# A change to a kernel

A Trainium2 kernel in raw Bass. Each change is traced through the code before it is run; then its result is given, and at the end why.

## The inputs

From the reference program:

~~~python
kernel_name = 'mk_vit_tower_d1_tok_img512_r4_f4bdf6'
~~~

The reference program's inputs, by name, type and shape:

~~~text
x: float32 [128, 3, 196, 196]
L0_tok_W: float32 [128, 588]
L0_tok_b: float32 [128]
L0_tok_token: float32 [1, 128]
L0_tok_pos: float32 [197, 128]
L0_attn_lambda_real: float32 [128]
L0_attn_lambda_imag: float32 [128]
L0_attn_B: float32 [128, 128, 2]
L0_attn_C: float32 [128, 128, 2]
L0_attn_D: float32 [128]
L0_attn_log_step: float32 [128, 1]
L0_ffn_w_gating: float32 [128, 6]
L0_ffn_gamma: float32 [128]
L0_ffn_w1: float32 [6, 128, 512]
L0_ffn_w2: float32 [6, 512, 128]
~~~

## The kernel

This version passes the check below. Parts that the changes do not touch are left out, as marked.

~~~python
from contextlib import ExitStack
import concourse.bass as bass
from concourse import mybir
ALU = mybir.AluOpType
ACT = mybir.ActivationFunctionType
AX = mybir.AxisListType.X
F32 = mybir.dt.float32
F32R = mybir.dt.float32r
BF16 = mybir.dt.bfloat16
I32 = mybir.dt.int32
U32 = mybir.dt.uint32
B = 128
HID = 128
GRID = 14
IN_DIM = 3 * 14 * 14
SEQ = GRID * GRID + 1
KC = IN_DIM // 128
KT = IN_DIM - KC * 128
TQ = 4
NQ = (SEQ - 1) // TQ
U = 7
XB = 4
E = 6
FF = 512
FC = FF // 128
EPS = 1e-5
GATE_EPS = 1e-9
CAPACITY = max(min(SEQ, int(SEQ * 6.0 / E)), 4)
assert CAPACITY == SEQ and NQ % U == 0
NTOK = B * SEQ
TILE = 512
TJ = TILE // 128
REGION = NTOK + TILE
NT = (NTOK + E * (TILE - 1)) // TILE
V = 5
NT += -NT % V
LISTED = 132
RAW = HID
ROW = HID + E
NOWHERE = float(NTOK + 1000)
MAXT = (NTOK + TILE - 1) // TILE
V_LR, V_LI, V_STEP, V_D, V_B, V_TOK, V_GAMMA, V_IMG = range(8)
C_ID, C_TRI, C_WT = 0, 128, 256
C_BASE = C_WT + TQ * E
C_GRID = C_BASE + E
C_K = C_GRID + MAXT
C_END = C_K + NT
def build(nc, x_main, x_tail, w_main, w_tail, vecs, posT, b_ri, c_hp, c_ph, wg, w1, w2, consts, out):
    with ExitStack() as ctx:
        def sb(name, shape, dt=F32):
            return ctx.enter_context(nc.sbuf_tensor(name, shape, dt))
        def sem(name):
            return ctx.enter_context(nc.semaphore(name))
        def psum(name, *shape):
            return ctx.enter_context(nc.psum_tensor(name, [128, *shape], F32))
# ... lines 56 to 61 left out
        lists = nc.dram_tensor("lists", [E * REGION + TILE, LISTED], F32).ap()
        cst = sb("cst", [128, C_END])
# ... lines 64 to 122 left out
        dest = sb("dest", [128, U, TQ], U32)
        base = sb("base", [128, 2, E])
        filler = sb("filler", [128, TJ, LISTED])
        count = sb("count", [1, E])
        cmp_t = sb("cmp_t", [1, E, MAXT])
        ntile = sb("ntile", [1, E])
        one_e = sb("one_e", [1, E])
        cum = sb("cum", [1, E])
        passed = sb("passed", [1, NT, E])
        expert_f = sb("expert_f", [1, NT])
        before = sb("before", [1, NT, E])
        before_f = sb("before_f", [1, NT])
        start_f = sb("start_f", [1, 3, NT])
        start_i = sb("start_i", [1, NT], I32)
        weights_f = sb("weights_f", [1, NT])
        weights_i = sb("weights_i", [1, NT], I32)
        base_i = sb("base_i", [1, E], I32)
        raw = sb("raw", [128, 2, FF])
        w1_full = sb("w1_full", [128, FF])
        w_all = sb("w_all", [128, E, 4, FF], F32R)
        patches = xm[:].rearrange("p u c n -> p (u c n)")
        used = [0]
        def in_patches(n, pattern, **sizes):
            used[0] += n
            assert used[0] <= XB * KC * TQ * B
            return patches[:, used[0] - n:used[0]].rearrange(pattern, **sizes)
        lt = in_patches(V * TJ * LISTED, "p (v j c) -> p v j c", v=V, j=TJ)
        xn = in_patches(TJ * HID, "p (j c) -> p j c", j=TJ)
        full = in_patches(FC * TILE, "p (c s) -> p c s", c=FC)
        y_t = u_b[:].rearrange("p t b -> p (t b)")
        res = in_patches(V * TJ * HID, "p (v j c) -> p v j c", v=V, j=TJ)
        w_t = sb("w_t", [128, 3, 4, FC, 128], F32R)
        xn_t = sb("xn_t", [128, 2, TILE], F32R)
        hidden = sb("hidden", [128, 2, FC, TILE], F32R)
        place_i = sb("place_i", [128, V, TJ], U32)
        consts_landed, vec_landed, w_landed = sem("consts_landed"), sem("vec_landed"), sem("w_landed")
        bc_landed = sem("bc_landed")
        pool_passed, dve_passed = sem("pool_passed"), sem("dve_passed")
        memsets_done, setup_dve, setup_act, setup_pe, setup_chain = (
            sem("memsets_done"), sem("setup_dve"), sem("setup_act"), sem("setup_pe"), sem("setup_chain"))
        x_landed = [sem(f"x_landed{q}") for q in range(U)]
        h_summed, h_copied = sem("h_summed"), sem("h_copied")
        hb_ready, moments1, stats1_parts = sem("hb_ready"), sem("moments1"), sem("stats1_parts")
        ve1_ready, nm1_ready, rs1_ready, norm1 = sem("ve1_ready"), sem("nm1_ready"), sem("rs1_ready"), sem("norm1")
# ... lines 167 to 179 left out
        den_ready, den1_ready, gate_ready = sem("den_ready"), sem("den1_ready"), sem("gate_ready")
        rank_ready, place_ready, base_ready, at_ready, destf_ready, dest_ready = (
            sem("rank_ready"), sem("place_ready"), sem("base_ready"), sem("at_ready"), sem("destf_ready"),
            sem("dest_ready"))
        listed = [sem(f"listed{q}") for q in range(U)]
        rows_left = sem("rows_left")
        plan_step, plan_ready, filled = sem("plan_step"), sem("plan_ready"), sem("filled")
        raw_landed = sem("raw_landed")
        w_high, w_low = sem("w_high"), sem("w_low")
# ... lines 189 to 198 left out
        def wait(eng, s, value):
            if not (isinstance(value, int) and value <= 0):
                eng.wait_ge(s, value)
        def exists(m):
            return not isinstance(m, int) or 0 <= m <= NQ
        def steps_of(m):
            return 1 if isinstance(m, int) and m == 0 else TQ
        def last_t(m):
            return TQ * m + 1
        HSLOT = [0, 1, 0, 1, 0, 1, 2]
        XSLOT = [0, 1, 2, 0, 1, 2, 3]
        SLOT3 = [0, 1, 0, 1, 2]
        def for_tiles(eng, step):
            for v in range(V):
                step(v, v)
            with eng.Fori(1, NT // V - 1) as i:
                first = i * V
                for v in range(V):
                    step(first + v, v, i)
            for v in range(V):
                step(NT - V + v, v)
        def for_steps(eng, step):
            for q in range(U):
                step(q + 1, q)
            with eng.Fori(1, NQ // U) as i:
                first = i * U
                for q in range(U):
                    step(first + (q + 1), q)
            for m in range(NQ + 1, NQ + 6):
                step(m, (m - 1) % U)
        def slot(q, lag):
            return (q - lag) % U
        @block.sync
        def _(sp):
            def load(m, q):
                wait(sp, h_summed, m - 3)
                ix = m - 1
                sp.dma_start(xm[:, XSLOT[q], :, :], x_main[ix] if isinstance(m, int) else
                             x_main[bass.ds(ix, 1)].rearrange("o p c n -> (o p) c n")).then_inc(x_landed[q], 16)
                sp.dma_start(xt[:, XSLOT[q], :], x_tail[ix] if isinstance(m, int) else
                             x_tail[bass.ds(ix, 1)].rearrange("o p n -> (o p) n")).then_inc(x_landed[q], 16)
            def load_expert(e):
                wait(sp, w_low, e)
                sp.dma_start(raw[:, 0, :], w1[e]).then_inc(raw_landed, 16)
                sp.dma_start(raw[:, 1, :], w2[e].rearrange("(p c) d -> p (c d)", c=FC)).then_inc(raw_landed, 16)
            sp.dma_start(pos[:], posT).then_inc(w_landed, 16)
            sp.dma_start(wg_sb[:], wg).then_inc(w_landed, 16)
            sp.dma_start(wm[:], w_main).then_inc(w_landed, 16)
            sp.dma_start(wt[:], w_tail).then_inc(w_landed, 16)
            sp.dma_start(chp[:], c_hp).then_inc(w_landed, 16)
            sp.dma_start(cst[:], consts).then_inc(consts_landed, 16)
            for q in range(U):
                load(q + 1, q)
                if 1 <= q <= E:
                    load_expert(q - 1)
            with sp.Fori(1, NQ // U) as i:
                first = sp.snap(i * U)
                for q in range(U):
                    load(first + (q + 1), q)
            def at(k):
                return slice(k, k + 1) if isinstance(k, int) else bass.ds(k, 1)
            def weights_of(k):
                start = sp.value_load(weights_i[0:1, at(k)], min_val=0, max_val=(E - 1) * 4 * FF)
                return w_all[:].rearrange("p e s f -> p (e s f)").bitcast(F32)[:, bass.ds(start, 4 * FF)]
            def load_weights(v, w_from):
                sp.dma_start(w_t[:, SLOT3[v]].rearrange("p s c f -> p (s c f)").bitcast(F32), w_from)\
                    .then_inc(w_tile_landed[v], 16)
            def rows_of(k):
                return lists[bass.ds(sp.value_load(start_i[0:1, at(k)], min_val=0, max_val=E * REGION), TILE), :]
            def load_rows(v, rows_from):
                sp.dma_start(lt[:, v, :, :], rows_from.rearrange("(j p) c -> p j c", p=128))\
                    .then_inc(tile_landed[v], 16)
            sp.wait_ge(plan_ready, 1)
            for e in range(E):
                end = sp.value_load(base_i[0:1, e:e + 1], min_val=e * REGION, max_val=e * REGION + NTOK)
                sp.dma_start(lists[bass.ds(end, TILE), :].rearrange("(j p) c -> p j c", p=128), filler[:])\
                    .then_inc(filled, 16)
            sp.dma_start(lists[E * REGION:E * REGION + TILE, :].rearrange("(j p) c -> p j c", p=128), filler[:])\
                .then_inc(filled, 16)
            sp.wait_ge(w_low, E)
            for k in range(2):
                load_weights(k, weights_of(k))
            sp.wait_ge(filled, 16 * (E + 1))
            for q in range(U):
                sp.wait_ge(listed[q], 16 * TQ * (NQ // U) + (16 if q == U - 1 else 0))
            for k in range(2):
                load_rows(k, rows_of(k))
            def load_tile(k, v, i=0):
                if not (isinstance(k, int) and k < 2):
                    w_from = weights_of(k)
                if not (isinstance(k, int) and k >= NT - 2):
                    rows_from = rows_of(k + 2)
                if not (isinstance(k, int) and k < 2):
                    sp.wait_ge(down_done, (k - 1) * FC)
                    load_weights(v, w_from)
                if not (isinstance(k, int) and k >= NT - 2):
                    wait(sp, combined, k + (3 - V))
                    load_rows((v + 2) % V, rows_from)
            for_tiles(sp, load_tile)
            for v in range(V):
                sp.wait_ge(stored[v], 16 * TJ * (NT // V))
        @block.tensor
        def _(pe):
# ... lines 302 to 305 left out
            def setup_operands():
                pe.wait_ge(setup_dve, 1)
                for c in range(2):
                    last = pe.transpose(ps_o[0][:, c * 128:(c + 1) * 128], bbar[:, c, :], ident)
                last.then_inc(setup_pe, 1)
                for c in range(2):
                    last = pe.matmul(ps_o[1][:, c * 64:c * 64 + E], chp[:, c, :], rhs_v[:, HID:ROW],
                                     start=True, stop=True)
                last.then_inc(setup_pe, 1)
# ... lines 315 to 329 left out
            def ranks(m):
                d = m - 4
                pe.wait_ge(chosen_ready, m - 3)
                wait(pe, base_ready, m - 4)
                n = steps_of(d)
                if n == TQ:
# ... lines 336 to 347 left out
            def step(m, q):
                a, b = m - 1, m - 2
                if exists(a):
                    pe.wait_ge(h_copied, m)
                    wait(pe, u_ready, m - 1)
                    for t in range(steps_of(a)):
                        last = pe.transpose(ps_ht[:, t * 128:(t + 1) * 128], h_t[:, HSLOT[slot(q, 1)], t, :], ident)
                    last.then_inc(hb_ready, 1)
                if exists(m):
                    pe.wait_ge(x_landed[q], 32 if isinstance(m, int) else 32 + x_iter(m, q))
                    for c in range(KC):
                        pe.matmul(ps_h[:], wm[:, c, :], xm[:, XSLOT[q], c, :], start=(c == 0), stop=False)
                        if c == 0 and exists(m - 4):
                            ranks(m)
                    pe.matmul(ps_h[:], wt[:], xt[:, XSLOT[q], :], start=False, stop=True).then_inc(h_summed, 1)
                elif exists(m - 4):
                    ranks(m)
                if isinstance(m, int) and m == 1:
                    setup_operands()
                if exists(b):
                    outputs(m, q, range(min(2, steps_of(b))))
                if exists(a):
                    pe.wait_ge(u_ready, m)
                    wait(pe, v_ready, m - 1)
                    for t in range(steps_of(a)):
                        last = pe.transpose(ps_ut[:, t * 128:(t + 1) * 128], u_b[:, t, :], ident)
                    last.then_inc(ut_ready, 1)
                if exists(b):
                    outputs(m, q, range(2, steps_of(b)))
                if exists(a):
                    pe.wait_ge(ut_high, m)
                    if isinstance(m, int) and m == 1:
                        pe.wait_ge(setup_dve, 2)
                    if exists(b):
                        pe.wait_ge(state_done, last_t(b))
                    n = steps_of(a) * B
                    for part in range(2):
                        for c in range(2):
                            pe.matmul(ps_bu[:, c, 0:n], bt[:, part, c, :], u_t[:, 0, 0:n], start=(part == 0), stop=False)
                    pe.wait_ge(ut_low, m)
                    for c in range(2):
                        last = pe.matmul(ps_bu[:, c, 0:n], bt[:, 0, c, :], u_t[:, 1, 0:n], start=False, stop=True)
                    last.then_inc(bu_ready, 1)
            iters = [None]
            def x_iter(m, q):
                return iters[0]
# ... lines 394 to 400 left out
            for m in range(NQ + 1, NQ + 6):
                step(m, (m - 1) % U)
            def split_product(out_ap, stationary, moving, start, stop, low_part, count):
                (wh, wl), (xh, xl) = stationary, moving
                pe.matmul(out_ap, wh, xh, start=start, stop=False)
                pe.matmul(out_ap, wl, xh, start=False, stop=False)
                pe.wait_ge(low_part, count)
                return pe.matmul(out_ap, wh, xl, start=False, stop=stop)
            def turn(k):
                pe.wait_ge(xn_ready, k + 1)
                wait(pe, xtl_ready, k)
                wait(pe, combined, k - 2)
                for j in range(TJ):
                    last = pe.transpose(ps_xt[:, j * 128:(j + 1) * 128], xn[:, j, :], ident)
                last.then_inc(xt_ready, 1)
            def back(k):
                pe.wait_ge(yt_copied, k + 1)
                if isinstance(k, int) and k == NT - 1:
                    pe.wait_ge(combined, k)
                for j in range(TJ):
                    last = pe.transpose(ps_y[:, j * 128:(j + 1) * 128], y_t[:, j * 128:(j + 1) * 128], ident)
                last.then_inc(y_ready, 1)
            def tile(k, v, i=None):
                w = w_t[:, SLOT3[v]]
                pe.wait_ge(w_tile_landed[v], (16 if k < V else 16 * (NT // V)) if i is None else i * 16 + 16)
                y = ps_yt[SLOT3[v]]
                pe.wait_ge(xth_ready, k + 1)
                for c in range(FC):
                    wait(pe, gelu_done, k * FC + (c + 1 - FC))
                    split_product(ps_g[c], (w[:, 0, c, :], w[:, 1, c, :]), (xn_t[:, 0, :], xn_t[:, 1, :]),
                                  True, True, xtl_ready, k + 1).then_inc(up_ready, 1)
                    if c == 0 and not (isinstance(k, int) and k < 2):
                        back(k - 2)
                if not (isinstance(k, int) and k == NT - 1):
                    turn(k + 1)
                wait(pe, yt_copied, k - 1)
                for c in range(FC):
                    pe.wait_ge(high_done, k * FC + (c + 1))
                    split_product(y[:], (w[:, 2, c, :], w[:, 3, c, :]), (hidden[:, 0, c, :], hidden[:, 1, c, :]),
                                  c == 0, c == FC - 1, low_done, k * FC + (c + 1)).then_inc(down_done, 1)
            turn(0)
            for_tiles(pe, tile)
# ... lines 443 to 445 left out
        def _(act):
            act.dma_start(vec[:], vecs).then_inc(vec_landed, 16)
            act.dma_start(bri[:], b_ri).then_inc(bc_landed, 16)
            act.dma_start(rhs_s[:, :, 0:HID], c_ph).then_inc(bc_landed, 16)
            act.wait_ge(memsets_done, 1)
            act.activation(warm[:], zeros[:, 0:1], ACT.Exp)
            act.wait_ge(vec_landed, 16)
            act.activation(lam[:, 0:1], vec[:, V_STEP:V_STEP + 1], ACT.Exp).then_inc(setup_act, 1)
            act.wait_ge(setup_act, 1)
            act.activation(lam[:, 1:2], vec[:, V_LR:V_LR + 1], ACT.Exp, scale=lam[:, 0:1]).then_inc(setup_act, 1)
            act.wait_ge(plan_step, 1)
            act.activation(lam[:, 8:10], lam[:, 6:8], ACT.Sin).then_inc(setup_act, 1)
            act.wait_ge(plan_step, 2)
            act.activation(h_t[:, HSLOT[U - 1], 0, :], zeros[:], ACT.Identity, bias=lam[:, 20:21]).then_inc(h_copied, 1)
            def high_parts(e):
                act.wait_ge(raw_landed, 32 * (e + 1))
                wait(act, w_low, e)
                src = raw[:, 0, :].rearrange("d (p c) -> d c p", c=FC)
                gamma = vec[:, V_GAMMA:V_GAMMA + 1]
                act.activation(w1_full[:].rearrange("d (c p) -> d c p", c=FC), src, ACT.Copy, scale=gamma)
                act.activation(w_all[:, e, 0, :].rearrange("d (c p) -> d c p", c=FC), src, ACT.Copy, scale=gamma)
                act.activation(w_all[:, e, 2, :], raw[:, 1, :], ACT.Copy).then_inc(w_high, 1)
            def step(m, q):
                a, b, d = m - 1, m - 2, m - 4
                if exists(a):
                    act.wait_ge(norm1, m)
                    act.wait_ge(hb_ready, m)
                    wait(act, ut_ready, m - 1)
                    for t in range(steps_of(a)):
                        last = act.activation(u_b[:, t, :], ps_ht[:, t * 128:(t + 1) * 128], ACT.Identity,
                                              bias=nmr1[:, t:t + 1], scale=rs1[:, t:t + 1])
                    last.then_inc(u_ready, 1)
                if exists(m):
                    act.wait_ge(h_summed, m)
                    wait(act, v_ready, m - 1)
                    for t in range(TQ):
                        col = TQ * (m - 1) + (t + 1)
                        bias = pos[:, col:col + 1] if isinstance(m, int) else pos[:, bass.ds(col, 1)]
                        last = act.activation(h_t[:, HSLOT[q], t, :], ps_h[:, t * 128:(t + 1) * 128], ACT.Identity,
                                              bias=bias)
                    last.then_inc(h_copied, 1)
                if exists(a):
                    act.wait_ge(ut_ready, m)
                    wait(act, bu_ready, m - 1)
                    n = steps_of(a) * B
                    act.activation(u_t[:, 0, 0:n], ps_ut[:, 0:n], ACT.Copy).then_inc(ut_high, 1)
                if exists(d):
                    n = steps_of(d)
                    act.wait_ge(scaled_ready, m - 3)
                    wait(act, gate_ready, m - 4)
                    act.activation(expd[:, 0:n, :], scaled[:, 0:n, :], ACT.Exp).then_inc(exp_ready, 1)
                if exists(b):
                    act.wait_ge(out_ready, m - 1)
                    qs = slot(q, 2)
                    wait(act, rows_left, m - 7)
                    n = steps_of(b)
                    for g in range((n + 1) // 2):
                        w = min(2, n - 2 * g)
                        last = act.activation(rows[:, qs, 2 * g:2 * g + w, :],
                                              ps_o[g][:, 0:w * ROW].rearrange("p (t c) -> p t c", t=w), ACT.Copy)
                    last.then_inc(row_copied, 1)
                if isinstance(m, int) and 1 <= m <= E:
                    high_parts(m - 1)
            for q in range(U):
                step(q + 1, q)
            with act.Fori(1, NQ // U) as i:
                first = i * U
                for q in range(U):
                    step(first + (q + 1), q)
            for m in range(NQ + 1, NQ + 6):
                step(m, (m - 1) % U)
            def turned_high(k):
                act.wait_ge(xt_ready, k + 1)
                wait(act, up_ready, k * FC)
                act.activation(xn_t[:, 0, :], ps_xt[:], ACT.Copy).then_inc(xth_ready, 1)
            def copy_y(k, v):
                act.wait_ge(down_done, k * FC + FC)
                wait(act, y_ready, k)
                act.activation(y_t, ps_yt[SLOT3[v]][:], ACT.Copy).then_inc(yt_copied, 1)
            def tile(k, v, i=None):
                for c in range(FC):
                    act.wait_ge(up_ready, k * FC + (c + 1))
                    wait(act, down_done, k * FC + (c + 1 - FC))
                    act.activation(hidden[:, 0, c, :], ps_g[c], ACT.Gelu).then_inc(high_done, 1)
                    act.activation(full[:, c, :], ps_g[c], ACT.Gelu).then_inc(gelu_done, 1)
                if not (isinstance(k, int) and k == NT - 1):
                    turned_high(k + 1)
                if not (isinstance(k, int) and k == 0):
                    copy_y(k - 1, (v - 1) % V)
            act.activation(warm[:], zeros[:, 0:1], ACT.Gelu)
# ... lines 536 to 539 left out
        def _(dve):
# ... lines 541 to 550 left out
            chain = [0]
            def link(ins):
                chain[0] += 1
                ins.then_inc(setup_chain, 1)
                dve.wait_ge(setup_chain, chain[0])
            def col(n):
                return lam[:, n:n + 1]
            def tt(o, x, y, op):
                return dve.tensor_tensor(o, x, y, op)
# ... lines 560 to 568 left out
            link(dve.tensor_scalar(col(6), col(5), 3.1415925, -3.1415925, ALU.min, ALU.max))
            dve.tensor_scalar(col(7), col(6), 0.5, None, ALU.mult).then_inc(plan_step, 1)
            lr, li = vec[:, V_LR:V_LR + 1], vec[:, V_LI:V_LI + 1]
            link(tt(col(16), lr, lr, ALU.mult))
# ... lines 573 to 575 left out
            link(tt(col(20), vec[:, V_TOK:V_TOK + 1], pos[:, 0:1], ALU.add))
            dve.tensor_scalar(pos[:, 1:SEQ], pos[:, 1:SEQ], vec[:, V_B:V_B + 1], None, ALU.add).then_inc(plan_step, 1)
            dve.wait_ge(setup_act, 3)
            tt(col(13), col(1), col(8), ALU.mult)
# ... lines 580 to 588 left out
            link(dve.scalar_tensor_tensor(out=col(19), in0=col(13), scalar=lr, in1=col(19), op0=ALU.mult,
                                          op1=ALU.subtract))
            link(tt(col(19), col(19), col(17), ALU.mult))
            dve.wait_ge(bc_landed, 32)
            dve.tensor_scalar(col(21), col(19), -1.0, None, ALU.mult)
            dve.tensor_scalar(bbar[:, 0, :], bri[:, 0, :], col(18), None, ALU.mult)
            link(dve.tensor_scalar(bbar[:, 1, :], bri[:, 1, :], col(18), None, ALU.mult))
            dve.scalar_tensor_tensor(out=bbar[:, 0, :], in0=bri[:, 1, :], scalar=col(21), in1=bbar[:, 0, :],
                                     op0=ALU.mult, op1=ALU.add)
# ... lines 598 to 600 left out
            dve.wait_ge(consts_landed, 16)
            tt(rhs_v[:, HID:ROW], wg_sb[:], ps_rank[:, 0:E], ALU.subtract)
            dve.tensor_copy(rhs_v[:, 0:HID], ident)
            dve.tensor_copy(tri[:], cst[:, C_TRI:C_TRI + 128])
            dve.tensor_copy(base[:, 0, :], cst[:, C_BASE:C_BASE + E])
            dve.tensor_scalar(rhs_s[:, 0, 0:HID], rhs_s[:, 0, 0:HID], 2.0, None, ALU.mult)
            dve.tensor_scalar(rhs_s[:, 1, 0:HID], rhs_s[:, 1, 0:HID], -2.0, None, ALU.mult).then_inc(setup_dve, 1)
            dve.wait_ge(setup_pe, 2)
            b_turned = ps_o[0][:, 0:256].rearrange("p (c h) -> p c h", c=2)
            link(dve.tensor_copy(bt[:, 0], b_turned))
            tt(bt[:, 1], b_turned, bt[:, 0].bitcast(F32), ALU.subtract)
            dve.wait_ge(setup_pe, 3)
            dve.tensor_scalar(rhs_s[:, 0, HID:ROW], ps_o[1][:, 0:E], 2.0, None, ALU.mult)
            dve.tensor_scalar(rhs_s[:, 1, HID:ROW], ps_o[1][:, 64:64 + E], -2.0, None, ALU.mult).then_inc(setup_dve, 1)
            dve.wait_ge(setup_dve, 2)
            re_l, im_l, neg_im_l = col(12), col(13), col(14)
            d_col = vec[:, V_D:V_D + 1]
            def bc_e(x, n):
                return x.rearrange("p (t o) -> p t o", o=1).broadcast_to([128, n, E])
            def step(m, q):
                a, b, c3, c4 = m - 1, m - 2, m - 3, m - 4
                if exists(a):
                    dve.wait_ge(hb_ready, m)
                    n = steps_of(a)
                    for t in range(n):
                        last = dve.bn_stats(st1[:, t, :], ps_ht[:, t * 128:(t + 1) * 128])
                    last.then_inc(stats1_parts, 1)
                if exists(a):
                    wait(dve, norm1, m - 1)
                    dve.wait_ge(stats1_parts, m)
                    dve.sem_inc(dve_passed, 1)
                    for t in range(steps_of(a)):
                        last = dve.bn_aggr(mv1[:, t, :], st1[:, t, :])
                    last.then_inc(moments1, 1)
                if exists(c4):
# ... lines 636 to 638 left out
                    def r_scaled():
                        dve.wait_ge(rs2_ready, k4)
                        dve.wait_ge(below_ready, k4)
                        tt(scaled[:, 0:n4, :], below[:, 0:n4, :], bc_e(rs2[:, 0, 0:n4], n4), ALU.mult)\
                            .then_inc(scaled_ready, 1)
                    def r_place():
                        dve.wait_ge(rank_ready, k4)
                        wait(dve, base_ready, k4 - 1)
                        tt(place[:, 0:n4, :], ps_rank[:, 0:n4 * E].rearrange("p (t e) -> p t e", e=E),
                           base[:, 0, :].rearrange("p (o e) -> p o e", o=1).broadcast_to([128, n4, E]), ALU.add)\
                            .then_inc(place_ready, 1)
                    def r_base():
                        dve.wait_ge(place_ready, k4)
                        tt(base[:, 0, :], base[:, 0, :], ps_rank[:, TQ * E:(TQ + 1) * E], ALU.add)\
                            .then_inc(base_ready, 1)
                    def r_sum():
                        dve.wait_ge(exp_ready, k4)
                        dve.tensor_reduce(exp_sum[:, 0:n4], expd[:, 0:n4, :], AX, ALU.add).then_inc(sum_ready, 1)
                    def r_others():
                        dve.scalar_tensor_tensor(out=others[:, 0:n4, :], in0=chosen[:, 0:n4, :], scalar=0.0,
                                                 in1=expd[:, 0:n4, :], op0=ALU.is_equal, op1=ALU.mult)\
                            .then_inc(others_ready, 1)
                    def r_at():
                        tt(listed_at[:, 0:n4, :], place[:, 0:n4, :], chosen[:, 0:n4, :], ALU.mult)\
                            .then_inc(at_ready, 1)
                    def r_second():
                        dve.wait_ge(others_ready, k4)
                        dve.tensor_reduce(second[:, 0:n4], others[:, 0:n4, :], AX, ALU.max).then_inc(second_ready, 1)
                    def r_destf():
                        dve.wait_ge(at_ready, k4)
                        dve.tensor_reduce(dest_f[:, 0:n4], listed_at[:, 0:n4, :], AX, ALU.add).then_inc(destf_ready, 1)
                    def r_den():
                        dve.wait_ge(sum_ready, k4)
                        dve.wait_ge(second_ready, k4)
                        dve.scalar_tensor_tensor(out=gate_den[:, 0:n4], in0=exp_sum[:, 0:n4], scalar=GATE_EPS,
                                                 in1=second[:, 0:n4], op0=ALU.mult, op1=ALU.add).then_inc(den_ready, 1)
                    def r_dest():
                        dve.wait_ge(destf_ready, k4)
                        dve.tensor_copy(dest[:, qs4, 0:n4], dest_f[:, 0:n4]).then_inc(dest_ready, 1)
                    def r_den1():
                        dve.wait_ge(den_ready, k4)
                        dve.tensor_scalar(gate_den1[:, 0:n4], gate_den[:, 0:n4], 1.0, None, ALU.add)\
                            .then_inc(den1_ready, 1)
                    def r_gate():
                        dve.wait_ge(den1_ready, k4)
                        dve.reciprocal(rows[:, qs4, 0:n4, HID + 2], gate_den1[:, 0:n4]).then_inc(gate_ready, 1)
                if exists(c3):
# ... lines 686 to 689 left out
                    def s_stats(ts):
                        if 0 in ts:
                            dve.wait_ge(row_copied, k3)
                        for t in ts:
                            last = dve.bn_stats(st2[:, t, :], rows[:, qs3, t, 0:HID])
                        if n3 - 1 in ts:
                            last.then_inc(stats2_parts, 1)
                    def s_top():
                        dve.tensor_reduce(top[:, 0:n3], row3[:, :, RAW:RAW + E], AX, ALU.max).then_inc(top_ready, 1)
                    def s_aggr():
                        for t in range(n3):
                            last = dve.bn_aggr(mv2[:, t, :], st2[:, t, :])
                        last.then_inc(moments2, 1)
                    def s_below():
                        wait(dve, scaled_ready, k3 - 1)
                        dve.wait_ge(stats2_parts, k3)
                        wait(dve, nmr2_ready, k3 - 1)
                        dve.wait_ge(top_ready, k3)
                        tt(below[:, 0:n3, :], row3[:, :, RAW:RAW + E], bc_e(top[:, 0:n3], n3), ALU.subtract)\
                            .then_inc(below_ready, 1)
                    def s_key():
                        dve.wait_ge(below_ready, k3)
                        dve.scalar_tensor_tensor(out=key[:, 0:n3, :], in0=below[:, 0:n3, :], scalar=0.0,
                                                 in1=tie_weight[:, 0:n3, :], op0=ALU.is_equal, op1=ALU.mult)\
                            .then_inc(key_ready, 1)
                    def s_keytop():
                        dve.wait_ge(key_ready, k3)
                        dve.tensor_reduce(key_top[:, 0:n3], key[:, 0:n3, :], AX, ALU.max).then_inc(keytop_ready, 1)
                    def s_chosen():
                        dve.wait_ge(keytop_ready, k3)
                        tt(chosen[:, 0:n3, :], key[:, 0:n3, :], bc_e(key_top[:, 0:n3], n3), ALU.is_equal)\
                            .then_inc(chosen_ready, 1)
                late = [r_place, r_base, r_at, r_destf, r_dest] if exists(c4) else []
                if exists(c3):
                    late += [lambda: s_stats(range(min(1, n3))), lambda: s_stats(range(1, min(2, n3))), s_top]
                if exists(b):
                    dve.wait_ge(bu_ready, m - 1)
                    wait(dve, out_ready, m - 2)
                    if isinstance(b, int) and b == 0:
                        dve.tensor_copy(states[:, TQ - 1, :, :], ps_bu[:, :, 0:B])
                        dve.tensor_copy(states[:, 0, :, :], ps_bu[:, :, 0:B]).then_inc(state_done, 1)
                    else:
                        for t in range(TQ):
                            T = last_t(b) - TQ + t
# ... lines 734 to 745 left out
                                                     in1=dd[:, 1, :], op0=ALU.mult, op1=ALU.add)\
                                .then_inc(state_done, 1)
                            if late:
                                late.pop(0)()
                for f in late:
                    f()
                if exists(c3):
                    s_stats(range(2, n3))
                if exists(a):
                    dve.wait_ge(ut_high, m)
                    n = steps_of(a) * B
                    tt(u_t[:, 1, 0:n], ps_ut[:, 0:n], u_t[:, 0, 0:n].bitcast(F32), ALU.subtract).then_inc(ut_low, 1)
                if exists(c4):
                    r_scaled()
                if exists(c3):
                    s_below()
                    s_aggr()
                    s_key()
                if exists(c4):
                    r_sum()
                    r_others()
                if isinstance(m, int) and 2 <= m < E + 2:
                    dve.wait_ge(w_high, m - 1)
                    w = w_all[:, m - 2]
                    tt(w[:, 1, :], w1_full[:], w[:, 0, :].bitcast(F32), ALU.subtract)
                    tt(w[:, 3, :], raw[:, 1, :], w[:, 2, :].bitcast(F32), ALU.subtract)\
                        .then_inc(w_low, 1)
                if exists(c3):
                    s_keytop()
                if exists(c4):
                    r_second()
                if exists(a):
                    n = steps_of(a)
                    sv = HSLOT[slot(q, 1)]
                    wait(dve, out_ready, m - 2)
                    turned = ps_ut[:, 0:n * B].rearrange("p (t b) -> p t b", t=n)
                    dve.scalar_tensor_tensor(out=v_t[:, sv, 0:n, :], in0=turned, scalar=d_col,
                                             in1=h_t[:, sv, 0:n, :], op0=ALU.mult, op1=ALU.add).then_inc(v_ready, 1)
                if exists(c4):
                    r_den()
                if exists(c3):
                    if exists(c4):
                        dve.wait_ge(rank_ready, k4)
                    s_chosen()
                if exists(c4):
                    r_den1()
                    r_gate()
            for_steps(dve, step)
            pchain = [2]
            def plink(ins):
                pchain[0] += 1
                ins.then_inc(plan_step, 1)
                dve.wait_ge(plan_step, pchain[0])
            dve.wait_ge(base_ready, NQ + 1)
            cst0 = cst[0:1, :]
            plink(tt(count[:], base[0:1, 0, :], cst0[:, C_BASE:C_BASE + E], ALU.subtract))
            plink(tt(cmp_t[:], count[:].rearrange("o (e j) -> o e j", j=1).broadcast_to([1, E, MAXT]),
                     cst0[:, C_GRID:C_GRID + MAXT].rearrange("o (e j) -> o e j", e=1).broadcast_to([1, E, MAXT]),
                     ALU.is_gt))
            plink(dve.tensor_reduce(ntile[:], cmp_t[:], AX, ALU.add))
            plink(dve.tensor_tensor_scan(cum[:], one_e[:], ntile[:], 0.0, ALU.mult, ALU.add))
            grid_k = cst0[:, C_K:C_K + NT]
            plink(tt(passed[:], grid_k.rearrange("o (k e) -> o k e", e=1).broadcast_to([1, NT, E]),
                     cum[:].rearrange("o (k e) -> o k e", k=1).broadcast_to([1, NT, E]), ALU.is_ge))
            plink(dve.tensor_reduce(expert_f[:], passed[:], AX, ALU.add))
            plink(tt(before[:], passed[:], ntile[:].rearrange("o (k e) -> o k e", k=1).broadcast_to([1, NT, E]),
                     ALU.mult))
            plink(dve.tensor_reduce(before_f[:], before[:], AX, ALU.add))
            plink(tt(start_f[:, 0, :], grid_k, before_f[:], ALU.subtract))
            plink(dve.tensor_scalar(start_f[:, 1, :], expert_f[:], float(REGION), None, ALU.mult))
            plink(dve.scalar_tensor_tensor(out=start_f[:, 2, :], in0=start_f[:, 0, :], scalar=float(TILE),
                                           in1=start_f[:, 1, :], op0=ALU.mult, op1=ALU.add))
            plink(dve.tensor_scalar(start_i[:], start_f[:, 2, :], float(E * REGION), None, ALU.min))
            plink(dve.tensor_scalar(weights_f[:], expert_f[:], float(4 * FF), None, ALU.mult))
            plink(dve.tensor_scalar(weights_i[:], weights_f[:], float((E - 1) * 4 * FF), None, ALU.min))
            dve.tensor_copy(base_i[:], base[0:1, 0, :]).then_inc(plan_ready, 1)
            def normalise(k, v, landed, parts):
                if parts[0] == 0:
                    dve.wait_ge(tile_landed[v], landed)
                    wait(dve, xt_ready, k)
                for j in parts:
                    last = dve.tensor_scalar(xn[:, j, :], lt[:, v, j, 0:HID], lt[:, v, j, HID:HID + 1],
                                             lt[:, v, j, HID + 1:HID + 2], ALU.mult, ALU.add)
                if parts[-1] == TJ - 1:
                    last.then_inc(xn_ready, 1)
            def turned_low(k):
                dve.wait_ge(xth_ready, k + 1)
                dve.tensor_tensor(xn_t[:, 1, :], ps_xt[:], xn_t[:, 0, :].bitcast(F32), ALU.subtract)\
                    .then_inc(xtl_ready, 1)
            def combine(k, v):
                wait(dve, results_left, k - 2)
                dve.tensor_copy(place_i[:, v, :], lt[:, v, :, HID + 3]).then_inc(placei_ready, 1)
                dve.wait_ge(y_ready, k + 1)
                for j in range(TJ):
                    last = dve.scalar_tensor_tensor(out=res[:, v, j, :], in0=ps_y[:, j * 128:(j + 1) * 128],
                                                    scalar=lt[:, v, j, HID + 2:HID + 3], in1=lt[:, v, j, 0:HID],
                                                    op0=ALU.mult, op1=ALU.add)
                last.then_inc(combined, 1)
            def tile(k, v, i=None):
                if not (isinstance(k, int) and k < 2):
                    combine(k - 2, (v - 2) % V)
                nv = (v + 2) % V
                landed = 16 * ((k + 2) // V + 1) if i is None else i * 16 + (16 if v + 2 < V else 32)
                for c in range(FC):
                    dve.wait_ge(gelu_done, k * FC + (c + 1))
                    dve.tensor_tensor(hidden[:, 1, c, :], full[:, c, :], hidden[:, 0, c, :].bitcast(F32),
                                      ALU.subtract).then_inc(low_done, 1)
                    if c in NORM and not (isinstance(k, int) and k >= NT - 2):
                        normalise(k + 2, nv, landed, NORM[c])
                if not (isinstance(k, int) and k == NT - 1):
                    turned_low(k + 1)
                if not (isinstance(k, int) and k >= NT - 2):
                    normalise(k + 2, nv, landed, NORM[FC])
            NORM = {1: [0], 2: [1], FC: [2, 3]}
# ... lines 860 to 866 left out
        def _(pool):
            def tt(o, x, y, op):
                return pool.tensor_tensor(o, x, y, op)
# ... lines 870 to 872 left out
            def scatter(m, q, c5):
                n = steps_of(c5)
                qs = slot(q, 5)
                pool.wait_ge(gate_ready, m - 4)
                pool.wait_ge(dest_ready, m - 4)
                pool.wait_ge(meta_ready, m - 4)
                pool.sem_inc(pool_passed, 1)
                for t in range(n):
                    pool.indirect_dma_start(
                        out=lists, out_offset=bass.IndirectOffsetOnAxis(ap=dest[:, qs, t:t + 1], axis=0),
                        in_=rows[:, qs, t, 0:LISTED], in_offset=None,
                        bounds_check=E * REGION - 1, oob_is_err=True).then_inc(listed[qs], 16)
            def factors(m, q, c4):
                n = steps_of(c4)
# ... lines 887 to 914 left out
            def step(m, q):
                a, c4, c5 = m - 1, m - 4, m - 5
                if exists(a):
                    n = steps_of(a)
                    pool.wait_ge(moments1, m)
                    wait(pool, u_ready, m - 1)
                    tt(ve1[:, 0:n], mv1[:, 0:n, 1], eps_t[:, 0:n], ALU.add).then_inc(ve1_ready, 1)
                    tt(nm1[:, 0:n], mv1[:, 0:n, 0], neg_t[:, 0:n], ALU.mult).then_inc(nm1_ready, 1)
                    pool.wait_ge(ve1_ready, m)
                    tt(rs1[:, 0:n], ve1[:, 0:n], half_t[:, 0, 0:n], ALU.pow).then_inc(rs1_ready, 1)
                    pool.wait_ge(rs1_ready, m)
                    pool.wait_ge(nm1_ready, m)
                    tt(nmr1[:, 0:n], nm1[:, 0:n], rs1[:, 0:n], ALU.mult).then_inc(norm1, 1)
                if exists(c4):
                    factors(m, q, c4)
                j = m - 6
                if exists(j):
                    qs = slot(q, 6)
                    own = 16 if qs == U - 1 else 0
                    if isinstance(m, int):
                        pool.wait_ge(listed[qs], 16 * TQ * ((j - 1) // U + 1) + own)
                    else:
                        pool.wait_ge(listed[qs], iters[0] + ((16 * TQ if q == U - 1 else 0) + own))
                    pool.sem_inc(rows_left, 1)
                if exists(c5):
                    scatter(m, q, c5)
# ... lines 941 to 950 left out
            def store_tile(k, v, i=0):
# ... lines 952 to 959 left out
                if not (isinstance(k, int) and k < 2):
                    pool.wait_ge(stored[(v - 2) % V], 16 * TJ * ((k - 2) // V + 1) if isinstance(k, int) else
                                 i * (16 * TJ) + (16 * TJ if v >= 2 else 0))
                    pool.sem_inc(results_left, 1)
            for_tiles(pool, store_tile)
def kernel(**inputs):
# ... lines 966 to 977 left out
    consts[:, C_WT:C_WT + TQ * E] = np.tile(np.arange(E, 0, -1), TQ)
# ... lines 979 to 999 left out
    for name in arrays:
        a = arrays[name] = np.ascontiguousarray(arrays[name])
        args.append(nc.dram_tensor(name, a.shape, mybir.dt.from_np(a.dtype), kind="ExternalInput").ap())
    args.append(nc.dram_tensor("out", (NTOK, HID), F32, kind="ExternalOutput").ap())
# ... lines 1004 to 1007 left out
~~~

## The check

Each version is built for the chip and then run in the instruction-level simulator with its race detector on. The run must end, and the outputs must be finite and agree with the reference within bounds. A version can fail by a data race, a semaphore race, a deadlock, NaN or inf, wrong values, a read of memory that it has not written, or a refusal by the build. The simulator fills memory that was never written with NaN and refuses most reads of bytes that still belong to an earlier tile.

## Change 1, to the kernel above

~~~diff
--- before.py
+++ after.py
@@ -137,8 +137,7 @@
         weights_f = sb("weights_f", [1, NT])
         weights_i = sb("weights_i", [1, NT], I32)
         base_i = sb("base_i", [1, E], I32)
-        raw = sb("raw", [128, 2, FF])
-        w1_full = sb("w1_full", [128, FF])
+        w1_full = sb("w1_full", [128, 2, FF])
         w_all = sb("w_all", [128, E, 4, FF], F32R)
         patches = xm[:].rearrange("p u c n -> p (u c n)")
         used = [0]
@@ -146,6 +145,8 @@
             used[0] += n
             assert used[0] <= XB * KC * TQ * B
             return patches[:, used[0] - n:used[0]].rearrange(pattern, **sizes)
+        raw = in_patches(2 * E * FF, "p (l e f) -> p l e f", l=2, e=E)
+        used[0] = 0
         lt = in_patches(V * TJ * LISTED, "p (v j c) -> p v j c", v=V, j=TJ)
         xn = in_patches(TJ * HID, "p (j c) -> p j c", j=TJ)
         full = in_patches(FC * TILE, "p (c s) -> p c s", c=FC)
@@ -237,10 +238,6 @@
                              x_main[bass.ds(ix, 1)].rearrange("o p c n -> (o p) c n")).then_inc(x_landed[q], 16)
                 sp.dma_start(xt[:, XSLOT[q], :], x_tail[ix] if isinstance(m, int) else
                              x_tail[bass.ds(ix, 1)].rearrange("o p n -> (o p) n")).then_inc(x_landed[q], 16)
-            def load_expert(e):
-                wait(sp, w_low, e)
-                sp.dma_start(raw[:, 0, :], w1[e]).then_inc(raw_landed, 16)
-                sp.dma_start(raw[:, 1, :], w2[e].rearrange("(p c) d -> p (c d)", c=FC)).then_inc(raw_landed, 16)
             sp.dma_start(pos[:], posT).then_inc(w_landed, 16)
             sp.dma_start(wg_sb[:], wg).then_inc(w_landed, 16)
             sp.dma_start(wm[:], w_main).then_inc(w_landed, 16)
@@ -249,12 +246,13 @@
             sp.dma_start(cst[:], consts).then_inc(consts_landed, 16)
             for q in range(U):
                 load(q + 1, q)
-                if 1 <= q <= E:
-                    load_expert(q - 1)
             with sp.Fori(1, NQ // U) as i:
                 first = sp.snap(i * U)
                 for q in range(U):
                     load(first + (q + 1), q)
+            sp.wait_ge(h_summed, NQ)
+            sp.dma_start(raw[:, 0], w1.rearrange("e d f -> d e f")).then_inc(raw_landed, 16)
+            sp.dma_start(raw[:, 1], w2.rearrange("e (p c) d -> p e (c d)", c=FC)).then_inc(raw_landed, 16)
             def at(k):
                 return slice(k, k + 1) if isinstance(k, int) else bass.ds(k, 1)
             def weights_of(k):
@@ -276,13 +274,13 @@
             sp.dma_start(lists[E * REGION:E * REGION + TILE, :].rearrange("(j p) c -> p j c", p=128), filler[:])\
                 .then_inc(filled, 16)
             sp.wait_ge(w_low, E)
-            for k in range(2):
-                load_weights(k, weights_of(k))
+            load_weights(0, weights_of(0))
             sp.wait_ge(filled, 16 * (E + 1))
             for q in range(U):
                 sp.wait_ge(listed[q], 16 * TQ * (NQ // U) + (16 if q == U - 1 else 0))
             for k in range(2):
                 load_rows(k, rows_of(k))
+            load_weights(1, weights_of(1))
             def load_tile(k, v, i=0):
                 if not (isinstance(k, int) and k < 2):
                     w_from = weights_of(k)
@@ -458,13 +456,13 @@
             act.wait_ge(plan_step, 2)
             act.activation(h_t[:, HSLOT[U - 1], 0, :], zeros[:], ACT.Identity, bias=lam[:, 20:21]).then_inc(h_copied, 1)
             def high_parts(e):
-                act.wait_ge(raw_landed, 32 * (e + 1))
-                wait(act, w_low, e)
-                src = raw[:, 0, :].rearrange("d (p c) -> d c p", c=FC)
+                act.wait_ge(raw_landed, 32)
+                wait(act, w_low, e - 1)
+                src = raw[:, 0, e, :].rearrange("d (p c) -> d c p", c=FC)
                 gamma = vec[:, V_GAMMA:V_GAMMA + 1]
-                act.activation(w1_full[:].rearrange("d (c p) -> d c p", c=FC), src, ACT.Copy, scale=gamma)
+                act.activation(w1_full[:, e % 2, :].rearrange("d (c p) -> d c p", c=FC), src, ACT.Copy, scale=gamma)
                 act.activation(w_all[:, e, 0, :].rearrange("d (c p) -> d c p", c=FC), src, ACT.Copy, scale=gamma)
-                act.activation(w_all[:, e, 2, :], raw[:, 1, :], ACT.Copy).then_inc(w_high, 1)
+                act.activation(w_all[:, e, 2, :], raw[:, 1, e, :], ACT.Copy).then_inc(w_high, 1)
             def step(m, q):
                 a, b, d = m - 1, m - 2, m - 4
                 if exists(a):
@@ -504,8 +502,9 @@
                         last = act.activation(rows[:, qs, 2 * g:2 * g + w, :],
                                               ps_o[g][:, 0:w * ROW].rearrange("p (t c) -> p t c", t=w), ACT.Copy)
                     last.then_inc(row_copied, 1)
-                if isinstance(m, int) and 1 <= m <= E:
-                    high_parts(m - 1)
+                if isinstance(m, int) and m in (NQ + 2, NQ + 3):
+                    for e in range(2) if m == NQ + 2 else range(2, E):
+                        high_parts(e)
             for q in range(U):
                 step(q + 1, q)
             with act.Fori(1, NQ // U) as i:
@@ -617,6 +616,40 @@
             d_col = vec[:, V_D:V_D + 1]
             def bc_e(x, n):
                 return x.rearrange("p (t o) -> p t o", o=1).broadcast_to([128, n, E])
+            def low_parts(e):
+                dve.wait_ge(w_high, e + 1)
+                w = w_all[:, e]
+                tt(w[:, 1, :], w1_full[:, e % 2, :], w[:, 0, :].bitcast(F32), ALU.subtract)
+                tt(w[:, 3, :], raw[:, 1, e, :], w[:, 2, :].bitcast(F32), ALU.subtract).then_inc(w_low, 1)
+            def plan():
+                pchain = [2]
+                def plink(ins):
+                    pchain[0] += 1
+                    ins.then_inc(plan_step, 1)
+                    dve.wait_ge(plan_step, pchain[0])
+                dve.wait_ge(base_ready, NQ + 1)
+                cst0 = cst[0:1, :]
+                plink(tt(count[:], base[0:1, 0, :], cst0[:, C_BASE:C_BASE + E], ALU.subtract))
+                plink(tt(cmp_t[:], count[:].rearrange("o (e j) -> o e j", j=1).broadcast_to([1, E, MAXT]),
+                         cst0[:, C_GRID:C_GRID + MAXT].rearrange("o (e j) -> o e j", e=1).broadcast_to([1, E, MAXT]),
+                         ALU.is_gt))
+                plink(dve.tensor_reduce(ntile[:], cmp_t[:], AX, ALU.add))
+                plink(dve.tensor_tensor_scan(cum[:], one_e[:], ntile[:], 0.0, ALU.mult, ALU.add))
+                grid_k = cst0[:, C_K:C_K + NT]
+                plink(tt(passed[:], grid_k.rearrange("o (k e) -> o k e", e=1).broadcast_to([1, NT, E]),
+                         cum[:].rearrange("o (k e) -> o k e", k=1).broadcast_to([1, NT, E]), ALU.is_ge))
+                plink(dve.tensor_reduce(expert_f[:], passed[:], AX, ALU.add))
+                plink(tt(before[:], passed[:], ntile[:].rearrange("o (k e) -> o k e", k=1).broadcast_to([1, NT, E]),
+                         ALU.mult))
+                plink(dve.tensor_reduce(before_f[:], before[:], AX, ALU.add))
+                plink(tt(start_f[:, 0, :], grid_k, before_f[:], ALU.subtract))
+                plink(dve.tensor_scalar(start_f[:, 1, :], expert_f[:], float(REGION), None, ALU.mult))
+                plink(dve.scalar_tensor_tensor(out=start_f[:, 2, :], in0=start_f[:, 0, :], scalar=float(TILE),
+                                               in1=start_f[:, 1, :], op0=ALU.mult, op1=ALU.add))
+                plink(dve.tensor_scalar(start_i[:], start_f[:, 2, :], float(E * REGION), None, ALU.min))
+                plink(dve.tensor_scalar(weights_f[:], expert_f[:], float(4 * FF), None, ALU.mult))
+                plink(dve.tensor_scalar(weights_i[:], weights_f[:], float((E - 1) * 4 * FF), None, ALU.min))
+                dve.tensor_copy(base_i[:], base[0:1, 0, :]).then_inc(plan_ready, 1)
             def step(m, q):
                 a, b, c3, c4 = m - 1, m - 2, m - 3, m - 4
                 if exists(a):
@@ -755,6 +788,11 @@
                     dve.wait_ge(ut_high, m)
                     n = steps_of(a) * B
                     tt(u_t[:, 1, 0:n], ps_ut[:, 0:n], u_t[:, 0, 0:n].bitcast(F32), ALU.subtract).then_inc(ut_low, 1)
+                if isinstance(m, int) and m == NQ + 3:
+                    low_parts(0)
+                    low_parts(1)
+                if isinstance(m, int) and m == NQ + 4:
+                    plan()
                 if exists(c4):
                     r_scaled()
                 if exists(c3):
@@ -764,12 +802,6 @@
                 if exists(c4):
                     r_sum()
                     r_others()
-                if isinstance(m, int) and 2 <= m < E + 2:
-                    dve.wait_ge(w_high, m - 1)
-                    w = w_all[:, m - 2]
-                    tt(w[:, 1, :], w1_full[:], w[:, 0, :].bitcast(F32), ALU.subtract)
-                    tt(w[:, 3, :], raw[:, 1, :], w[:, 2, :].bitcast(F32), ALU.subtract)\
-                        .then_inc(w_low, 1)
                 if exists(c3):
                     s_keytop()
                 if exists(c4):
@@ -791,34 +823,8 @@
                     r_den1()
                     r_gate()
             for_steps(dve, step)
-            pchain = [2]
-            def plink(ins):
-                pchain[0] += 1
-                ins.then_inc(plan_step, 1)
-                dve.wait_ge(plan_step, pchain[0])
-            dve.wait_ge(base_ready, NQ + 1)
-            cst0 = cst[0:1, :]
-            plink(tt(count[:], base[0:1, 0, :], cst0[:, C_BASE:C_BASE + E], ALU.subtract))
-            plink(tt(cmp_t[:], count[:].rearrange("o (e j) -> o e j", j=1).broadcast_to([1, E, MAXT]),
-                     cst0[:, C_GRID:C_GRID + MAXT].rearrange("o (e j) -> o e j", e=1).broadcast_to([1, E, MAXT]),
-                     ALU.is_gt))
-            plink(dve.tensor_reduce(ntile[:], cmp_t[:], AX, ALU.add))
-            plink(dve.tensor_tensor_scan(cum[:], one_e[:], ntile[:], 0.0, ALU.mult, ALU.add))
-            grid_k = cst0[:, C_K:C_K + NT]
-            plink(tt(passed[:], grid_k.rearrange("o (k e) -> o k e", e=1).broadcast_to([1, NT, E]),
-                     cum[:].rearrange("o (k e) -> o k e", k=1).broadcast_to([1, NT, E]), ALU.is_ge))
-            plink(dve.tensor_reduce(expert_f[:], passed[:], AX, ALU.add))
-            plink(tt(before[:], passed[:], ntile[:].rearrange("o (k e) -> o k e", k=1).broadcast_to([1, NT, E]),
-                     ALU.mult))
-            plink(dve.tensor_reduce(before_f[:], before[:], AX, ALU.add))
-            plink(tt(start_f[:, 0, :], grid_k, before_f[:], ALU.subtract))
-            plink(dve.tensor_scalar(start_f[:, 1, :], expert_f[:], float(REGION), None, ALU.mult))
-            plink(dve.scalar_tensor_tensor(out=start_f[:, 2, :], in0=start_f[:, 0, :], scalar=float(TILE),
-                                           in1=start_f[:, 1, :], op0=ALU.mult, op1=ALU.add))
-            plink(dve.tensor_scalar(start_i[:], start_f[:, 2, :], float(E * REGION), None, ALU.min))
-            plink(dve.tensor_scalar(weights_f[:], expert_f[:], float(4 * FF), None, ALU.mult))
-            plink(dve.tensor_scalar(weights_i[:], weights_f[:], float((E - 1) * 4 * FF), None, ALU.min))
-            dve.tensor_copy(base_i[:], base[0:1, 0, :]).then_inc(plan_ready, 1)
+            for e in range(2, E):
+                low_parts(e)
             def normalise(k, v, landed, parts):
                 if parts[0] == 0:
                     dve.wait_ge(tile_landed[v], landed)
~~~

### Trace

1. Hunks in the diff's order.
 - `raw` [128, 2, FF] goes, and `w1_full` grows to [128, 2, FF].
 - `raw` becomes a view of `xm`, `in_patches(2 * E * FF, ...)`, after which `used[0] = 0`.
 - SP: `load_expert` and its calls go. Two whole-tensor DMAs into `raw[:, 0]` and `raw[:, 1]` come after the Fori, behind `sp.wait_ge(h_summed, NQ)`.
 - SP: `load_weights(1, ...)` moves behind the row loads.
 - ACT `high_parts`: waits `raw_landed` 32 and `w_low` e-1, and writes `w1_full[:, e % 2]`.
 - ACT step: the calls move from m = 1..6 to m = NQ+2 (e = 0, 1) and m = NQ+3 (e = 2..5).
 - DVE: new functions `low_parts(e)` and `plan()`.
 - DVE step: `low_parts(0)` and `low_parts(1)` at m = NQ+3, `plan()` at m = NQ+4. The old low-part block at m = 2..7 goes.
 - DVE tail: the inline plan goes, and `low_parts(2..5)` runs after `for_steps`.

2. Numbers. SEQ = 197, NQ = 49, U = 7, so NQ+1..NQ+5 = 50..54. `patches` holds XB*KC*TQ*B = 4*4*4*128 = 8192 floats. `raw` takes 2*6*512 = 6144, under the assert. After the reset, `lt` takes 2640, `xn` 512, `full` 2048 and `res` 2560, in total 7760, as before. SBUF use falls by 4096 bytes per partition for `raw` and rises by 2048 for `w1_full`, so space does not decide.

3. Does the raw load overwrite patches still being read? PE reads `xm` in the matmuls of step m into `ps_h`, and the last matmul of that group carries `.then_inc(h_summed, 1)`. Steps 1..49 give 49 increments. The TensorE page states that matmuls start and complete in program order, so `sp.wait_ge(h_summed, NQ)` covers every reader. The earlier loads into `xm` were awaited by PE through `x_landed[q]` before those matmuls. This is closed by that SP wait.

4. Are the DMA shapes sound? `raw[:, 0]` is [128, 6, 512]; `w1` rearranged "e d f -> d e f" is [128, 6, 512]. `w2` under "e (p c) d -> p e (c d)" with c = 4 is [128, 6, 512], with c and d adjacent in memory. Both sides keep a contiguous last dim, and dim 0 is the partition. Each DMA adds 16 to `raw_landed`, and the only waited value is the full total of 32.

5. Later overwriting of `raw` by `lt`: `load_rows` on SP follows `sp.wait_ge(w_low, E)`, which needs all six `low_parts`. Each of those follows its `w_high`, so ACT's reads are done as well. `xn`, `full` and `res` are written only after rows land. Ordered.

6. `w1_full` in two buffers: `high_parts(e)` overwrites slot e % 2, last read by `low_parts(e-2)`, whose end makes `w_low` = e-1. The wait `wait(act, w_low, e - 1)` has that value: e = 0 and 1 emit nothing, e = 2 waits 1, e = 3 waits 2, e = 4 waits 3, e = 5 waits 4. The data is protected. What remains is whether those values can be reached where ACT waits for them.

7. ACT at m = 51 (NQ+2): after its step work it runs `high_parts(0)` and `high_parts(1)`. `raw_landed` reaches 32 once SP passes `h_summed` 49, which PE gave at m = 49. SP waits on nothing else before. `w_high` becomes 2.

8. DVE at m = 52 (NQ+3): `low_parts(0)` waits `w_high` 1 and `low_parts(1)` waits 2, both met by step 7. `w_low` becomes 2. Later in this step `r_sum` waits `exp_ready`. ACT's step 52 issues the exp under `if exists(d)` (d = 48) before its `high_parts` calls, so DVE passes step 52.

9. ACT at m = 52, end: `for e in ... range(2, E): high_parts(e)`.
 - e = 2 waits `w_low` 1, met.
 - e = 3 waits `w_low` 2, met.
 - e = 4 waits `w_low` 3. The third increment comes from `low_parts(2)`.
 
 Where is `low_parts(2)`? It is in `for e in range(2, E): low_parts(e)`, placed after `for_steps(dve, step)`. DVE must therefore finish steps 53 and 54 first. Does DVE's step 53 need anything ACT issues after this point?

10. DVE at m = 53 (NQ+4): c4 = 49, `exists(c4)` holds since 49 <= NQ. The step runs `late` (`r_place` to `r_dest`), then `plan()`, `r_scaled()`, then `r_sum()`, whose first line is `dve.wait_ge(exp_ready, k4)`. The assignment of `k4` is in left-out lines. The printed lines around it fix its value. ACT waits `scaled_ready, m - 3` for the same block d = m - 4, and PE's `ranks` waits `chosen_ready, m - 3`. `plan()` waits `base_ready, NQ + 1` in this very step. All count block 49 as the 50th, so k4 = m - 3 = 50.

11. Increments of `exp_ready`: ACT adds one per step with `exists(d)`, d = 0 at m = 4 up to d = 49 at m = 53. After ACT's step 52 the count is 49. The 50th belongs to ACT's step 53, which in ACT's in-order program stands behind `high_parts(4)`. So ACT waits for `w_low` 3, which only DVE's code after `for_steps` gives. DVE waits for `exp_ready` 50, which only ACT's step 53 gives. The cycle has no other supplier: the sole printed increment of `w_low` is the last line of `low_parts`, and the sole one of `exp_ready` is that ACT activation.

12. Could ACT slip past on some schedule? `wait` skips only values <= 0, and 3 is emitted as a `wait_ge`. ACT's queue is strict FIFO by the PSUM page of the Trainium skill, so the exp of step 53 cannot overtake. The stall does not depend on timing.

13. Remaining places. `plan()` at m = 53: `r_base` for c4 = 49 sits in `late`, flushed before. PE's `ranks(53)` needs `chosen_ready` 50, given by DVE's step 52 with c3 = 49. So `plan_ready` is raised, and SP then stops at `sp.wait_ge(w_low, E)`, with `w_low` at 2. `plink` still starts at 2, matching the two earlier `plan_step` increments. Moving `load_weights(1)` later adds only an order behind the waits on `filled` and `listed` and behind `load_rows`. Pool's `scatter` at m = 54 would wait `gate_ready` 50, also never given. `factors` and `store_tile` are partly left out, but cannot increment `w_low` on DVE's behalf in any printed line.

14. Weighing: aliasing, space, shapes and double buffering hold. The fault is placement: four `high_parts` in ACT's step NQ+3, of which the third needs a `low_parts` that DVE issues after its last step, while DVE's step NQ+4 needs ACT's step NQ+4. It is certain on every schedule, and no race or bad value was found ahead of it. The run is expected to stop with ACT, DVE, SP, PE and Pool all waiting: a deadlock.

Verdict before the run: it deadlocks (chance of passing: 3 in 100).

### Result

The version deadlocked.

~~~text
DeadlockException: Deadlock detected!
simulate(): machine quiescent with 19 timeline(s) still parked — deadlock:
  core 0 I-1635: parked on SemWait { wait: SyncWait { sync_type: semaphore, id: 190, ant_name: Some("xn_ready"), wait_mode: sem_ge_imm, wait_value: Some(1), wait_reg: None }, receive_overhead_ns: 29 }
  core 0 I-269: parked on SemWait { wait: SyncWait { sync_type: semaphore, id: 179, ant_name: Some("w_low"), wait_mode: sem_ge_imm, wait_value: Some(6), wait_reg: None }, receive_overhead_ns: 0 }
  core 0 I-3131: parked on SemWait { wait: SyncWait { sync_type: semaphore, id: 179, ant_name: Some("w_low"), wait_mode: sem_ge_imm, wait_value: Some(3), wait_reg: None }, receive_overhead_ns: 8 }
  core 0 I-5005: parked on SemWait { wait: SyncWait { sync_type: semaphore, id: 153, ant_name: Some("exp_ready"), wait_mode: sem_ge_imm, wait_value: Some(50), wait_reg: None }, receive_overhead_ns: 7 }
[cut]
~~~

## Trying a fix

Steps 9 to 11 found this fault. I-3131, parked on `w_low` 3, is the ACT wait of `high_parts(4)`; I-5005, parked on `exp_ready` 50, is DVE's `r_sum` at m = 53; I-269, on `w_low` 6, is SP. The printed message is cut.

~~~diff
--- before.py
+++ after.py
@@ -503,6 +503,6 @@
                                               ps_o[g][:, 0:w * ROW].rearrange("p (t c) -> p t c", t=w), ACT.Copy)
                     last.then_inc(row_copied, 1)
-                if isinstance(m, int) and m in (NQ + 2, NQ + 3):
-                    for e in range(2) if m == NQ + 2 else range(2, E):
+                if isinstance(m, int) and NQ + 2 <= m <= NQ + 4:
+                    for e in range(2 * (m - NQ - 2), 2 * (m - NQ - 1)):
                         high_parts(e)
             for q in range(U):
~~~

Experts 4 and 5 now follow the 50th exp at m = 53, so DVE can finish its steps and reach `low_parts(2)` and `low_parts(3)`, which give the awaited counts 3 and 4. Each expert still runs once, in order, with unchanged slots and space. The remaining risk is a hidden fault in the tail: `plan()` now lets the filler writes start sooner beside scatters. Their rows are disjoint, so passing is likely. Chance of passing: 88 in 100.

The patched version passed the check.

The pass confirms that no stall is left once `high_parts(4)` and `high_parts(5)` follow the exp of step 53; the patched version was not run on a chip. This cures the fault. It gives up issuing those two calls before ACT's step `NQ + 4`; step `NQ + 5` would do as well. The forecast's "`plan()` now lets the filler writes start sooner" belongs to change 1, because the patch does not move `plan()`.

## Why change 1 failed

A wait inside an in-order stream must be met by increments whose suppliers need nothing that this stream issues behind the wait.

Before the change, ACT's step m (for m = 2 to 6) waited for `w_low` m - 1, and DVE gave that count in its own step m from parts that ACT had made in step m - 1. Where step m has an exp (from m = 4 on), ACT issues it before that wait, so DVE's step m could reach the increment.

A chip would hang too (not run): each engine executes its own instruction stream and synchronizes only through semaphores, as the Trainium skill's architecture page says.

The trace in hindsight. The trace's forecast of a deadlock was right, and steps 9 to 11 decided it. Step 10 rested on the left-out assignment of `k4`, inferred from the neighbouring waits; the message's value for `exp_ready` confirms it. The message also bears out step 13's SP stop on `w_low`; the Pool wait on `gate_ready` is not visible in the cut output. The patched version's result settles that the aliasing, shapes and double buffering of steps 2 to 6 pass the check.

To carry over. When work that waits for another engine is moved, or the work that supplies the awaited count, find for each wait the increment that meets it, and check that its supplier reaches it without needing anything the waiting engine issues after that wait.
